# A change to a kernel

A Trainium2 kernel in Tile for eight cores. Each change is traced through the code before it is run; then its result is given, and at the end why.

## The inputs

From the reference program:

~~~python
kernel_name = 'mk_decoder_preln_d1_seqx_r2_d578eb'
~~~

The reference program's inputs, by name, type and shape, before any split over the cores:

~~~text
x: bfloat16 [8, 512, 512]
ctx_1024: bfloat16 [8, 512, 512]
L0_attn_W_attn: bfloat16 [512, 1536]
L0_attn_b_attn: bfloat16 [1536]
L0_attn_W_proj: bfloat16 [512, 512]
L0_attn_b_proj: bfloat16 [512]
L0_attn_q_gamma: bfloat16 [32]
L0_attn_q_beta: bfloat16 [32]
L0_attn_k_gamma: bfloat16 [32]
L0_attn_k_beta: bfloat16 [32]
L0_xattn_Wq: bfloat16 [512, 512]
L0_xattn_bq: bfloat16 [512]
L0_xattn_Wk: bfloat16 [512, 512]
L0_xattn_bk: bfloat16 [512]
L0_xattn_Wv: bfloat16 [512, 512]
L0_xattn_bv: bfloat16 [512]
L0_xattn_Wo: bfloat16 [512, 512]
L0_xattn_bo: bfloat16 [512]
L0_ffn_w_gate: bfloat16 [2048, 512]
L0_ffn_w_up: bfloat16 [2048, 512]
L0_ffn_w_down: bfloat16 [512, 2048]
~~~

## The kernel

This version passes the check below. Parts that the changes do not touch are left out, as marked.

~~~python
import contextlib
import concourse.bass as bass
import concourse.tile as tile
from concourse import mybir
DT = mybir.dt
F32, BF16, FP16 = DT.float32, DT.bfloat16, DT.float16
ALU = mybir.AluOpType
AF = mybir.ActivationFunctionType
AX = mybir.AxisListType
MESH = ("core_a", "core_b", "hbm")
P, T, D, H, HD, INNER = 128, 512, 512, 16, 32, 2048
NT = T // P
NC = D // P
UH = 4
NU = NT * H // UH
UT = H // UH
NCH = 8
EPS = 1e-5
NEG = -1e30
CAUSAL = -1e9
SCALE = HD ** -0.5
GROUPS = [list(range(8))]
# ... lines 23 to 30 left out
def kernel(tc, ins, outs):
    nc = tc.nc
    out = outs[0]
    V, S, G, PE = nc.vector, nc.scalar, nc.gpsimd, nc.tensor
    with contextlib.ExitStack() as es:
        cp = es.enter_context(tc.sbuf_pool(name="const", bufs=1))
        wp = es.enter_context(tc.sbuf_pool(name="work", bufs=2))
        sp = es.enter_context(tc.sbuf_pool(name="small", bufs=4))
        ps_o = es.enter_context(tc.psum_pool(name="ps_o", bufs=1))
        pro_stack = contextlib.ExitStack()
        pro = pro_stack.enter_context(tc.sbuf_pool(name="pro", bufs=1))
        ps_pro = pro_stack.enter_context(tc.psum_pool(name="ps_pro", bufs=7))
# ... lines 43 to 60 left out
        x_sb = cp.tile([P, NT, D], BF16, name="x_sb")
        xr = ins["x"][0].rearrange("(t p) d -> p t d", p=P)
        nc.sync.dma_start(out=x_sb[:, 0], in_=xr[:, 0])
        nc.sync.dma_start(out=x_sb[:, 1], in_=xr[:, 1])
        wattn = pro.tile([P, NC, 3 * D], BF16, name="wattn")
# ... lines 66 to 68 left out
        nc.sync.dma_start(out=x_sb[:, 2:4], in_=xr[:, 2:4])
        rvec = {}
        for n, w in (("L0_attn_b_attn", 3 * D), ("L0_attn_q_gamma", HD), ("L0_attn_q_beta", HD), ("L0_attn_k_gamma", HD),
                     ("L0_attn_k_beta", HD), ("L0_xattn_bk", D), ("L0_xattn_bv", D), ("L0_xattn_bq", D),
                     ("L0_attn_b_proj", D), ("L0_xattn_bo", D)):
            rvec[n] = (cp if n in ("L0_attn_b_proj", "L0_xattn_bo") else pro).tile([1, w], BF16, name="row" + n)
        small = list(rvec)
        def load_rows(names):
            for n in names:
                nc.sync.dma_start(out=rvec[n][:], in_=ins[n][:].unsqueeze(0))
# ... lines 79 to 82 left out
        for n in ("Wk", "Wv", "Wq", "Wo"):
            wT[n] = (pro if n in ("Wk", "Wv") else cp).tile([P, NC, D], BF16, name="wT" + n)
# ... lines 85 to 87 left out
        wproj = cp.tile([P, NC, D], BF16, name="wproj")
# ... lines 89 to 91 left out
        nc.sync.dma_start_transpose(out=wl[:, 0].rearrange("p (c o) -> p c o", c=NC), in_=ins["L0_ffn_w_gate"][:, :])
        nc.sync.dma_start_transpose(out=wl[:, 1].rearrange("p (c o) -> p c o", c=NC), in_=ins["L0_ffn_w_up"][:, :])
        nc.sync.dma_start_transpose(out=wl[:, 2].rearrange("p (c o) -> p c o", c=2), in_=ins["L0_ffn_w_down"][:, :])
        nc.sync.dma_start_transpose(out=wT["Wo"][:], in_=ins["L0_xattn_Wo"][:, :])
        def const(shape, dtype, name, value):
            t = cp.tile(shape, dtype, name=name)
            V.memset(t[:], value)
            return t
        neghalf = const([P, 1], F32, "neghalf", -0.5)
        eps_col = const([P, 1], F32, "eps_col", EPS)
        magic = const([P, 1], F32, "magic", -1536.0)
        ident = const([P, P], BF16, "ident", 0.0)
        G.affine_select(out=ident[:], in_=ident[:], compare_op=ALU.not_equal, fill=1.0, base=0, pattern=[[-1, P]], channel_multiplier=1)
        cmask = const([P, P], BF16, "cmask", 0.0)
        G.affine_select(out=cmask[:], in_=cmask[:], compare_op=ALU.is_ge, fill=CAUSAL, base=0, pattern=[[-1, P]], channel_multiplier=1)
        hmask = const([P, 4], F32, "hmask", 1.0)
        G.affine_select(out=hmask[:], in_=hmask[:], compare_op=ALU.is_ge, fill=0.0, base=0, pattern=[[-HD, 4]], channel_multiplier=1)
        G.affine_select(out=hmask[:], in_=hmask[:], compare_op=ALU.is_ge, fill=0.0, base=HD - 1, pattern=[[HD, 4]], channel_multiplier=-1)
        ones_row = const([1, P], BF16, "ones_row", 1.0)
        ones_bf = const([P, P], BF16, "ones_bf", 1.0)
        ones_f = const([P, P], F32, "ones_f", 1.0)
        blk = const([P, P], BF16, "blk", 1.0 / HD)
        V.tensor_tensor(blk[:].rearrange("p (a b) -> p a b", a=4), blk[:].rearrange("p (a b) -> p a b", a=4),
                        hmask[:].unsqueeze(2).to_broadcast([P, 4, HD]), ALU.mult)
        cen = cp.tile([P, P], BF16, name="cen")
        V.tensor_tensor(cen[:], ident[:], blk[:], ALU.subtract)
        nident = cp.tile([P, P], BF16, name="nident")
        V.tensor_scalar(nident[:], ident[:], -1.0, None, ALU.mult)
        ident16 = cp.tile([P, P], FP16, name="ident16")
        V.tensor_copy(ident16[:], ident[:])
        tgt = cp.tile([P, UH, 8], F32, name="tgt")
        for j in range(8):
            V.memset(tgt[:, :, j:j + 1], float(2 * (31 - j) - T))
        def transpose_tile(dst, src, n):
            for a in range(0, n, 4):
                pt = pm([P, 4, P], BF16)
                for c in range(4):
                    PE.transpose(pt[:, c], src[:, (a + c) * P:(a + c + 1) * P], ident[:])
                S.copy(dst[:, a:a + 4], pt[:])
        def transpose_q(dst, src, n):
            for a in range(0, n, 4):
                pt = pm([P, 4, P], FP16)
                for c in range(4):
                    PE.transpose(pt[:, c], src[:, (a + c) * P:(a + c + 1) * P], ident16[:])
# ... lines 136 to 158 stand in the diff
            pc0 = pm([P, 20])
            for j in range(lo, hi):
                if j < 8:
                    row = rvec["L0_attn_b_attn"][:, j * P:(j + 1) * P]
                elif j < 12:
                    n = ("q_gamma", "q_beta", "k_gamma", "k_beta")[j - 8]
                    rep = pro.tile([1, 4, HD], BF16, name="rep" + n)
                    V.tensor_copy(rep[:], rvec["L0_attn_" + n][:].unsqueeze(1).to_broadcast([1, 4, HD]))
                    row = rep[:].rearrange("p a b -> p (a b)")
                else:
                    row = rvec["L0_xattn_bk" if j < 16 else "L0_xattn_bq"][:, (j % 4) * P:(j % 4 + 1) * P]
                PE.matmul(pc0[:, j:j + 1], row, ones_row[0:1, 0:1], start=True, stop=True)
            V.tensor_copy(colf[:, lo:hi], pc0[:, lo:hi])
            for a, b in ((8, 10), (16, 20)):
                if lo <= a < hi:
                    V.tensor_scalar(colf[:, a:b], colf[:, a:b], SCALE, None, ALU.mult)
        qT = cp.tile([P, 4, T], BF16, name="qT")
        kpad = cp.tile([P, H, T], BF16, name="kpad")
        qk = {}
        def qk_mm(b):
            pq = pm([P, T])
            for c in range(NC):
                PE.matmul(pq[:], wattn[:, c, b * P:(b + 1) * P], hT[:, c], start=c == 0, stop=c == NC - 1)
            raw = pro.tile([P, T], BF16, name="qraw", bufs=2)
            V.tensor_scalar(raw[:], pq[:], colf[:, b:b + 1], None, ALU.add)
            qk[b] = raw
        def qk_cen(b):
            pc = pm([P, T])
            PE.matmul(pc[:], cen[:], qk[b][:], start=True, stop=True)
            sq = pro.tile([P, T], BF16, name="sq", bufs=2)
            S.activation(sq[:], pc[:], AF.Square)
            qk[b] = pc, sq
        def qk_var(b):
            pc, sq = qk[b]
            pv = pm([P, T])
            PE.matmul(pv[:], blk[:], sq[:], start=True, stop=True)
            rstd = pro.tile([P, T], F32, name="rstd", bufs=2)
            S.activation(rstd[:], pv[:], AF.Abs_reciprocal_sqrt, bias=eps_col[:])
            qk[b] = pc, rstd
        def qk_out(b):
            pc, rstd = qk.pop(b)
            j = 8 if b < 4 else 10
            qn = pro.tile([P, T], BF16, name="qn", bufs=2)
            V.scalar_tensor_tensor(qn[:], pc[:], colf[:, j:j + 1], rstd[:], ALU.mult, ALU.mult)
            if b < 4:
                V.tensor_scalar(qT[:, b], qn[:], colf[:, j + 1:j + 2], None, ALU.add)
            else:
                for r in range(4):
                    (V, G, G, V)[r].tensor_scalar(kpad[:, (b - 4) * 4 + r], qn[:], colf[:, j + 1:j + 2], hmask[:, r:r + 1], ALU.add, ALU.mult)
        vaug = cp.tile([P, NT, H, HD + 1], BF16, name="vaug")
        G.memset(vaug[:, :, :, HD:HD + 1], 1.0)
        xvaug = cp.tile([P, NT, H, HD + 1], BF16, name="xvaug")
        G.memset(xvaug[:, :, :, HD:HD + 1], 1.0)
        xkpad = cp.tile([P, H, T], BF16, name="xkpad")
        def values(dst, t, src, w, brow):
            pv = pm([P, D])
            for c in range(NC):
                PE.matmul(pv[:], src[:, c, t * P:(t + 1) * P], w[:, c], start=c == 0, stop=False)
            PE.matmul(pv[:], ones_row[:], brow, start=False, stop=True)
            S.copy(dst[:, t, :, 0:HD], pv[:].rearrange("p (h d) -> p h d", h=H))
        def v_self(t):
            values(vaug, t, hT, wattn[:, :, 2 * D:], rvec["L0_attn_b_attn"][:, 2 * D:])
        def v_ctx(t):
            values(xvaug, t, ctxT, wT["Wv"], rvec["L0_xattn_bv"][:])
        def k_ctx(b):
            pk = pm([P, T])
            for c in range(NC):
                PE.matmul(pk[:], wT["Wk"][:, c, b * P:(b + 1) * P], ctxT[:, c], start=c == 0, stop=c == NC - 1)
            kt = pro.tile([P, T], BF16, name="kt")
            S.activation(kt[:], pk[:], AF.Identity, bias=colf[:, 12 + b:13 + b])
            qk["c", b] = kt
        def k_ctx_pad(b):
            kt = qk.pop(("c", b))
            for r in range(4):
                V.tensor_scalar(xkpad[:, b * 4 + r], kt[:], hmask[:, r:r + 1], None, ALU.mult)
        wscale = cp.tile([P, 9], F32, name="wscale")
        wall = cp.tile([P, 8, 3, 1024], BF16, name="wall")
        parts = cp.tile([P, 4], F32, name="wparts")
        allp = cp.tile([P, 8, 4], F32, name="allp")
        V.memset(parts[:], 0.0)
        def w_abs(wi):
            junk = pro.tile([P, 1024], BF16, name="junk")
            S.activation(junk[:], wl[:, wi], AF.Abs, accum_out=parts[:, wi:wi + 1])
        def w_share():
            with tc.collective(replica_groups=GROUPS, shared_outs=[allp[:]], sems=1) as cc:
                cc.remote_dma_broadcast_einops(allp[:], parts[:], remote_sem=cc.sems[0], repeat="R p f -> S p R f")
                cc.wait_inc(cc.sems[0], 16, acquire=[allp[:]])
        def w_scale():
            tot = cp.tile([P, 4], F32, name="wtot")
            V.tensor_reduce(tot[:], allp[:].rearrange("p r f -> p f r"), AX.X, ALU.add)
            pt = pm([P, 4])
            PE.matmul(pt[:, 0:3], ones_f[:], tot[:, 0:3], start=True, stop=True)
            V.tensor_scalar(wscale[:, 0:3], pt[:, 0:3], 1.0 / (D * INNER), 1e-5, ALU.mult, ALU.max)
            V.tensor_scalar(wscale[:, 3:6], wscale[:, 0:3], 0.5, None, ALU.mult)
            V.tensor_scalar(wscale[:, 6:9], wscale[:, 0:3], -0.5, None, ALU.mult)
        def w_ternary(wi):
            neg = pro.tile([P, 1024], BF16, name="junk")
            V.tensor_scalar(neg[:], wl[:, wi], wscale[:, 6 + wi:7 + wi], None, ALU.is_lt)
            V.scalar_tensor_tensor(wl[:, wi], wl[:, wi], wscale[:, 3 + wi:4 + wi], neg[:], ALU.is_gt, ALU.subtract)
        def w_send():
            with tc.collective(replica_groups=GROUPS, shared_outs=[wall[:]], sems=1) as cc:
                cc.remote_dma_broadcast_einops(wall[:].rearrange("p r a b -> p r (a b)"), wl[:].rearrange("p a b -> p (a b)"),
                                               remote_sem=cc.sems[0], repeat="R p f -> S p R f")
                cc.wait_inc(cc.sems[0], 16, acquire=[wall[:]])
        x1s, xqs, x2s, osb, selfo = {}, {}, {}, {}, {}
# ... lines 264 to 272 stand in the diff
            transpose_tile(ov[key][:], o[:].rearrange("p h d -> p (h d)"), NC)
        def out_project(key, w, brow):
            pp = pm([P, D])
            for c in range(NC):
                PE.matmul(pp[:], ov[key][:, c], w[:, c], start=c == 0, stop=False)
            PE.matmul(pp[:], ones_row[:], brow[:], start=False, stop=True)
            ov[key] = pp
        sv = {}
        def self_smm(i, hs):
            nk = i + 1
            if hs[0] == 0:
                selfo[i] = wp.tile([P, H, HD], BF16, name="o"), sp.tile([P, H], F32, name="mx")
            s = pm([P, len(hs), nk * P])
            for e, h in enumerate(hs):
                PE.matmul(s[:, e], qT[:, h // 4, i * P:nk * P], kpad[:, h, 0:nk * P], start=True, stop=False)
                PE.matmul(s[:, e, i * P:nk * P], ident[:], cmask[:], start=False, stop=True)
            sv[i, hs[0]] = s
        def self_max(i, hs):
            g = len(hs)
            mx = selfo[i][1][:, hs[0]:hs[0] + g]
            V.tensor_reduce(mx, sv[i, hs[0]][:], AX.X, ALU.max)
            dg = wp.tile([P, 4, P], BF16, name="dg", bufs=4)
            if g == 1:
                G.tensor_scalar(dg[:, 0], ident[:], mx, -1.0, ALU.mult, ALU.mult)
            else:
                G.tensor_tensor(dg[:, 0:g], nident[:].unsqueeze(1).to_broadcast([P, g, P]), mx.unsqueeze(2).to_broadcast([P, g, P]), ALU.mult)
            sv[i, hs[0]] = dg
        def self_exp(i, hs):
            nk, n = i + 1, (i + 1) * len(hs)
            dg = sv[i, hs[0]]
            st = pd()
            for e, h in enumerate(hs):
                for j in range(nk):
                    o = st[:, e * nk + j]
                    PE.matmul(o, kpad[:, h, j * P:(j + 1) * P], qT[:, h // 4, i * P:nk * P], start=True, stop=False)
                    PE.matmul(o, ones_bf[:], dg[:, e], start=False, stop=j != i)
                    if j == i:
                        PE.matmul(o, cmask[:], ident[:], start=False, stop=True)
            pT = wp.tile([P, 4, P], BF16, name="pTs", bufs=3)
            S.activation(pT[:, 0:n], st[:, 0:n], AF.Exp)
            sv[i, hs[0]] = pT
        def self_pv(i, hs):
            pT = sv.pop((i, hs[0]))
            for e, h in enumerate(hs):
                for j in range(i + 1):
# ... lines 318 to 333 stand in the diff
            transpose_tile(h2T[:], sv[i][:], NC)
            sv[i] = h2T
        def self_q(i):
            xq = wp.tile([P, 4, P], BF16, name="xq", bufs=4)
            pq = pm([P, 4, P])
            for b in range(4):
                for c in range(NC):
                    PE.matmul(pq[:, b], wT["Wq"][:, c, b * P:(b + 1) * P], sv[i][:, c], start=c == 0, stop=c == NC - 1)
            for b in range(4):
                S.activation(xq[:, b], pq[:, b], AF.Identity, bias=colf[:, 16 + b:17 + b], scale=SCALE)
# ... lines 344 to 350 stand in the diff
        def scores(nm, n):
            bank = nm if mode[0] == "main" else "ea"[n % 2]
# ... lines 353 to 359 stand in the diff
                s = cv.pop(("a", n))
# ... lines 361 to 367 stand in the diff
                for r in range(3):
# ... lines 369 to 385 stand in the diff
            pen = fp.tile([P, T], BF16, name="pen", bufs=3)
            G.tensor_scalar(pen[:], sg[:], 1.0, NEG, ALU.add, ALU.mult)
            cv["pen", n] = pen
        def below_mask(n):
            PE.matmul(cv["b", n][:], ident[:], cv.pop(("pen", n))[:], start=False, stop=True, skip_group_check=True)
        def below_max(n):
            u, k = n // UH, n % UH
# ... lines 393 to 404 stand in the diff
            S.activation(lack[:], cv.pop(("e", n))[:], AF.Relu, bias=thr[u][:, k:k + 1], scale=-1.0)
            pen = fp.tile([P, T], BF16, name="pen2", bufs=3)
            G.tensor_scalar(pen[:], lack[:], NEG, negs[u][:, k, 0:1], ALU.mult, ALU.add)
            cv["pen2", n] = pen
        def attend_exp(n):
            h = n % H
            pen = cv.pop(("pen2", n))
            st = pd()
            for j in range(4):
                PE.matmul(st[:, j], xkpad[:, h, j * P:(j + 1) * P], xqs[n // H][:, h // 4], start=True, stop=False)
                PE.matmul(st[:, j], pen[:, j * P:(j + 1) * P], ident[:], start=False, stop=True)
            pT = fp.tile([P, 4, P], BF16, name="pT", bufs=3)
            S.activation(pT[:], st[:], AF.Exp)
            cv["pT", n] = pT
        def attend_pv(n):
            pT = cv.pop(("pT", n))
            for j in range(4):
# ... lines 422 to 455 stand in the diff
            fst[i][2] = qbT
            fst[i].append(fp.tile([P, INNER], F32, name="gu"))
            fst[i].append(sp.tile([P, 4], F32, name="gmax"))
        def ffn_gate(i, k):
            am, qbT = fst[i][1:3]
            pg = pm([P, 512])
            for c in range(NC):
                PE.matmul(pg[:], qbT[:, c], wall[:, 2 * k:2 * k + 2, 0, c * 256:(c + 1) * 256], start=c == 0, stop=c == NC - 1)
            th = fp.tile([P, 512], F32, name="th", bufs=2)
            S.activation(th[:], pg[:], AF.Tanh, scale=am[:, 2:3])
            if i == NT - 1:
                sg = fp.tile([P, 512], F32, name="sg", bufs=2)
                V.scalar_tensor_tensor(sg[:], th[:], 1.0, pg[:], ALU.add, ALU.mult)
                fst[i, k] = sg
                return
            gs = fp.tile([P, 512], F32, name="gs")
            S.activation(gs[:], pg[:], AF.Copy, scale=am[:, 2:3])
            sg = fp.tile([P, 512], F32, name="sg", bufs=2)
            G.tensor_scalar(th[:], th[:], 1.0, 1.0, ALU.mult, ALU.add)
            G.tensor_tensor(sg[:], th[:], gs[:], ALU.mult)
            fst[i, k] = sg
        def ffn_up(i, k):
            qbT = fst[i][2]
            pu = pm([P, 512])
            for c in range(NC):
# ... lines 481 to 504 stand in the diff
            if a == 0:
                fst[i][4] = pm([P, D])
            pd, gqT = fst[i][4], fst[i][3]
            for c in range(a, a + 4):
                PE.matmul(pd[:], gqT[:, c], wall[:, c // 2, 2, (c % 2) * 512:(c % 2) * 512 + 512], start=c == 0, stop=c == 15)
        def ffn_res(i):
            x3 = wp.tile([P, D + NT], BF16, name="x3")
            V.memset(x3[:, D:], 0.0)
            if i in misses:
                V.tensor_scalar(x3[:, D:], misses[i][:], 1.0, None, ALU.min)
            V.scalar_tensor_tensor(x3[:, 0:D], fst[i][4][:], fst[i][1][:, 2:3], fst[i][0][:], ALU.mult, ALU.add)
            fst[i] = x3
        def ffn_gather(i):
            gath = fp.tile([P, 8, D + NT], BF16, name="gath")
            with tc.collective(replica_groups=GROUPS, shared_outs=[gath[:]], sems=1) as cc:
                cc.remote_dma_broadcast_einops(gath[:], fst[i][:], remote_sem=cc.sems[0], repeat="R p f -> S p R f")
                cc.wait_inc(cc.sems[0], 16, acquire=[gath[:]])
            nc.sync.dma_start(out=outr[i], in_=gath[:, :, 0:D])
            fst[i] = gath
        misses = {}
        def count_misses():
            u = wp.tile([P, N], F32, name="missu")
            V.tensor_scalar(u[:], cnts[:], 0.5, (T - 48) / 2.0, ALU.mult, ALU.add)
            r = wp.tile([P, N], F32, name="missr")
            V.tensor_scalar(r[:], u[:], 12582912.0, None, ALU.add)
            V.tensor_scalar(r[:], r[:], -12582912.0, 0.0, ALU.add, ALU.max)
            V.tensor_scalar(r[:], r[:], 7.0, None, ALU.min)
            V.tensor_tensor(r[:], r[:], u[:], ALU.not_equal)
            bad = sp.tile([P, NT], F32, name="bad")
            V.tensor_reduce(bad[:], r[:].rearrange("p (i h) -> p i h", i=NT), AX.X, ALU.add)
            tot = pm([P, NT])
            PE.matmul(tot[:], ones_f[:], bad[:], start=True, stop=True)
            misses[NT - 1] = sp.tile([P, NT], F32, name="miss")
            V.tensor_copy(misses[NT - 1][:], tot[:])
        def redo_if_missed():
            flag = sp.tile([P, 1 + NT], F32, name="flag")
            V.tensor_reduce(flag[:, 1:], fst[NT - 1][:, :, D:].rearrange("p r i -> p i r"), AX.X, ALU.max)
            V.tensor_reduce(flag[:, 0:1], flag[:, 1:], AX.X, ALU.max)
            flagi = sp.tile([P, 1 + NT], DT.int32, name="flagi")
            V.tensor_copy(flagi[:], flag[:])
            misses.clear()
            missed = nc.values_load(flagi[0:1, 0:1], min_val=0, max_val=1)
            with tc.If(missed > 0):
                for i in range(NT):
                    here = nc.values_load(flagi[0:1, 1 + i:2 + i], min_val=0, max_val=1)
                    with tc.If(here > 0):
                        redo(i)
        def redo(i):
            for n in range(i * H, (i + 1) * H):
                scores("e", n)
                y = fp.tile([P, T], F32, name="gs")
                S.copy(y[:], cv.pop(("e", n))[:])
                t8 = fp.tile([P, 4, 8], F32, name="t8", bufs=2)
                for r in range(4):
                    V.max(t8[:, r], y[:])
                    V.match_replace(y[:], t8[:, r], y[:], NEG)
                V.tensor_scalar(y[:], y[:], 0.5 * NEG, NEG, ALU.is_gt, ALU.mult)
                V.tensor_scalar(t8[:, 0, 0:1], t8[:, 0, 0:1], -1.0, None, ALU.mult)
                pen = cv["pen2", n] = fp.tile([P, T], BF16, name="pen2", bufs=3)
# ... lines 564 to 583 stand in the diff
        def pat(slot, order, f):
            pev[slot].append((order, len(pev[slot]), f))
        for t, b in enumerate(B):
            pat(t, 4, lambda b=b: qk_mm(b))
            pat(t + 1, 3, lambda b=b: qk_cen(b))
            pat(t + 1, 6, lambda b=b: qk_var(b))
            pat(t + 2, 2, lambda b=b: qk_out(b))
        pat(1, 8, lambda: columns(12, 20))
        for b in range(4):
            pat(2 + 2 * b, 8, lambda b=b: k_ctx(b))
            pat(3 + 2 * b, 9, lambda b=b: k_ctx_pad(b))
        for t, slot in enumerate((7, 9, 11, 12)):
            pat(slot, 8, lambda t=t: v_self(t))
            pat(13 + t, 8, lambda t=t: v_ctx(t))
        for wi in range(3):
            pat(6 + wi, 9, lambda wi=wi: w_abs(wi))
            pat(14 + wi, 9, lambda wi=wi: w_ternary(wi))
        pat(10, 9.5, w_share)
        pat(13, 9, w_scale)
        pat(17, 9, w_send)
        for g, (ta, tb) in enumerate(((5, 10), (7, 10), (9, 11), (10, 12))):
            hs = tuple(range(4 * g, 4 * g + 4))
            pat(ta, 8.5, lambda hs=hs: self_smm(0, hs))
# ... lines 607 to 615 stand in the diff
        for _ in range(60):
            PE.matmul(warm[:], ones_bf[:], ones_bf[:], start=True, stop=True)
        ln1_stats(0)
        ln1_stats(1)
        ln1_out(0)
        ln1_stats(2)
        ln1_out(1)
        ln1_stats(3)
        ln1_out(2)
        ln1_out(3)
        columns(0, 12)
        for slot in pev:
            for _, _, f in sorted(slot, key=lambda e: e[:2]):
                f()
        mode[0] = "main"
        pro_stack.close()
# ... lines 632 to 644 stand in the diff
            sb = n + LB if n < N - UH else N + 1 + (n - N + UH) // 2
            at(sb, 5.5, lambda n=n: scores("b", n))
# ... lines 647 to 652 stand in the diff
            at(sa, 5, lambda n=n: scores("e", n))
# ... lines 654 to 660 stand in the diff
        for h in range(H):
            start[2, (h,)], start[3, (h,)] = 6 + h, 22 + h
        for h in range(0, H, 2):
# ... lines 664 to 685 stand in the diff
~~~

## The check

Each version is built for the chip and then run in the instruction-level simulator with its race detector on. The run must end, and the outputs must be finite and agree with the reference within bounds. A version can fail by a data race, a semaphore race, a deadlock, NaN or inf, wrong values, a read of memory that it has not written, or a refusal by the build. The simulator fills memory that was never written with NaN and refuses most reads of bytes that still belong to an earlier tile. Tile gives a tile its slot at its first write; tiles of one tag take their slots in the order in which the code first writes them, while other ready work may be reordered; a deadlock over slots is found when the kernel is built.

## Change 1, to the kernel above

~~~diff
--- before.py
+++ after.py
@@ -136,23 +136,29 @@
                 S.activation(dst[:, a:a + 4], pt[:], AF.Identity, bias=magic[:])
         hT = pro.tile([P, NC, T], BF16, name="hT")
         ln1 = {}
-        def ln_mean_var(src):
-            st = sp.tile([P, 6], F32, name="st")
-            V.bn_stats(st[:], src)
-            mv = sp.tile([P, 2], F32, name="mv")
-            V.bn_aggr(mv[:], st[:])
-            rs = sp.tile([P, 2], F32, name="rs")
-            V.tensor_scalar(rs[:, 0:1], mv[:, 1:2], EPS, None, ALU.add)
-            G.tensor_tensor(rs[:, 0:1], rs[:, 0:1], neghalf[:], ALU.pow)
-            return mv, rs
-        def ln_apply(eng, dst, src, mv, rs):
+        def ln_stats(src, into):
+            def stats():
+                into["st"] = sp.tile([P, 6], F32, name="st")
+                V.bn_stats(into["st"][:], src())
+            def aggr():
+                into["mv"] = sp.tile([P, 2], F32, name="mv")
+                V.bn_aggr(into["mv"][:], into["st"][:])
+            def power():
+                into["rs"] = sp.tile([P, 2], F32, name="rs")
+                V.tensor_scalar(into["rs"][:, 0:1], into["mv"][:, 1:2], EPS, None, ALU.add)
+                G.tensor_tensor(into["rs"][:, 0:1], into["rs"][:, 0:1], neghalf[:], ALU.pow)
+            return [stats, aggr, power]
+        def ln_apply(eng, dst, src, ln):
+            mv, rs = ln["mv"], ln["rs"]
             V.tensor_scalar(rs[:, 1:2], mv[:, 0:1], rs[:, 0:1], -1.0, ALU.mult, ALU.mult)
             eng.tensor_scalar(dst, src, rs[:, 0:1], rs[:, 1:2], ALU.mult, ALU.add)
         def ln1_stats(t):
-            ln1[t] = ln_mean_var(x_sb[:, t])
+            ln1[t] = {}
+            for f in ln_stats(lambda: x_sb[:, t], ln1[t]):
+                f()
         def ln1_out(t):
             h = wp.tile([P, D], BF16, name="h")
-            ln_apply(V, h[:], x_sb[:, t], *ln1[t])
+            ln_apply(V, h[:], x_sb[:, t], ln1[t])
             transpose_tile(hT[:, :, t * P:(t + 1) * P], h[:], NC)
         colf = cp.tile([P, 20], F32, name="colf")
         def columns(lo, hi):
@@ -264,9 +270,14 @@
         outr = out.rearrange("r (t p) d -> t p r d", p=P)
         obank = ps_o.tile([P, 3, UH, HD + 1], F32, name="obank")
         def normalize(o, o_ps):
-            rec = sp.tile([P, UH, 1], F32, name="rec")
-            V.reciprocal(rec[:], o_ps[:, :, HD:HD + 1])
-            V.tensor_tensor(o, o_ps[:, :, 0:HD], rec[:].to_broadcast([P, UH, HD]), ALU.mult)
+            r = []
+            def inverse():
+                r.append(sp.tile([P, UH, 1], F32, name="rec"))
+                V.reciprocal(r[0][:], o_ps[:, :, HD:HD + 1])
+            return [inverse, lambda: V.tensor_tensor(o(), o_ps[:, :, 0:HD], r[0][:].to_broadcast([P, UH, HD]), ALU.mult)]
+        def run(steps):
+            for f in steps:
+                f()
         ov = {}
         def out_transpose(key, o):
             ov[key] = wp.tile([P, NC, P], BF16, name="oT")
@@ -318,16 +329,16 @@
                     PE.matmul(obank[:, int(i == 1), h % UH], pT[:, e * (i + 1) + j], vaug[:, j, h], start=j == 0, stop=j == i)
         def self_norm(i, hs):
             h = hs[-1]
-            if h % UH == UH - 1:
-                normalize(selfo[i][0][:, h - UH + 1:h + 1], obank[:, int(i == 1)])
+            return normalize(lambda: selfo[i][0][:, h - UH + 1:h + 1], obank[:, int(i == 1)]) if h % UH == UH - 1 else []
         def self_ln(i):
-            x1 = wp.tile([P, D], F32, name="x1", bufs=4)
-            V.tensor_tensor(x1[:], ov["s", i][:], x_sb[:, i], ALU.add)
-            x1s[i] = x1
-            sv[i] = ln_mean_var(x1[:])
+            def add():
+                x1s[i] = wp.tile([P, D], F32, name="x1", bufs=4)
+                V.tensor_tensor(x1s[i][:], ov["s", i][:], x_sb[:, i], ALU.add)
+            ln = sv[i] = {}
+            return [add] + ln_stats(lambda: x1s[i][:], ln)
         def self_ln2(i):
             h2 = wp.tile([P, D], BF16, name="h")
-            ln_apply(G, h2[:], x1s[i][:], *sv[i])
+            ln_apply(G, h2[:], x1s[i][:], sv[i])
             sv[i] = h2
         def self_ln3(i):
             h2T = wp.tile([P, NC, P], BF16, name="h2T")
@@ -344,7 +355,7 @@
             xqs[i] = xq
         def self_steps(i):
             return [lambda: out_transpose(("s", i), selfo[i][0]), lambda: out_project(("s", i), wproj, rvec["L0_attn_b_proj"]),
-                    lambda: self_ln(i), lambda: self_ln2(i), lambda: self_ln3(i), lambda: self_q(i)]
+                    self_ln(i), lambda: self_ln2(i), lambda: self_ln3(i), lambda: self_q(i)]
         N = NT * H
         negs, y8s, thr, cands, tops, cv = {}, {}, {}, {}, {}, {}
         cnts = cp.tile([P, NT * H], F32, name="cnts")
@@ -353,7 +364,7 @@
             s = banks[bank].tile([P, T], F32, name=bank)
             PE.matmul(s[:], xqs[n // H][:, n % H // 4], xkpad[:, n % H], start=True, stop=True, skip_group_check=True)
             cv[nm, n] = s
-        def cand(n):
+        def cand(n, chains):
             ch, rounds = [], []
             if n < N:
                 cd = cv["cd", n] = fp.tile([P, NCH * 8], F32, name="cands", bufs=3)
@@ -361,7 +372,7 @@
                 for c in range(NCH):
                     ch.append(lambda c=c: V.max(cd[:, c * 8:(c + 1) * 8], s[:, c * (T // NCH):(c + 1) * (T // NCH)]))
             u, k = (n - 1) // UH, (n - 1) % UH
-            if n > 0:
+            if 0 < n <= N:
                 if k == 0:
                     tops[u] = fp.tile([P, UH, 3, 8], F32, name="tops", bufs=2)
                 pd = cv.pop(("cd", n - 1))
@@ -369,17 +380,30 @@
                     rounds.append(lambda r=r: V.max(tops[u][:, k, r], pd[:]))
                     if r < 2:
                         rounds.append(lambda r=r: V.match_replace(pd[:], tops[u][:, k, r], pd[:], NEG))
-            for j in range(NCH):
+                if k == UH - 1:
+                    rounds += pivots(u)
+            chains = [list(c) for c in chains]
+            j = 0
+            while j < max(len(ch), len(rounds)) or chains:
                 if j < len(rounds):
                     rounds[j]()
                 if j < len(ch):
                     ch[j]()
-            if n > 0 and k == UH - 1:
-                negs[u] = fp.tile([P, UH, 2], F32, name="negs", bufs=5)
-                hi = sp.tile([P, UH], F32, name="hi")
+                if chains and j > 0:
+                    c = chains.pop(0)
+                    c.pop(0)()
+                    if c:
+                        chains.append(c)
+                j += 1
+        def pivots(u):
+            hi = sp.tile([P, UH], F32, name="hi")
+            def above():
+                negs[u] = fp.tile([P, UH, 2], F32, name="negs", bufs=6)
                 V.tensor_scalar(hi[:], tops[u][:, :, 2, 7], -1.0 - 2.0 ** -20, None, ALU.mult)
-                V.tensor_scalar(negs[u][:, :, 0], tops[u][:, :, 0, 0], -1.0, None, ALU.mult)
+            def both():
                 V.scalar_tensor_tensor(negs[u][:, :, 1], tops[u][:, :, 2, 7], -1.0 + 2.0 ** -20, hi[:], ALU.mult, ALU.max)
+                G.tensor_scalar(negs[u][:, :, 0], tops[u][:, :, 0, 0], -1.0, None, ALU.mult)
+            return [above, both]
         def below_sign(n):
             sg = fp.tile([P, T], BF16, name="sgn", bufs=2)
             S.activation(sg[:], cv["b", n][:], AF.Sign, bias=negs[n // UH][:, n % UH, 1:2], accum_out=cnts[:, n:n + 1])
@@ -393,12 +417,14 @@
             if k == 0:
                 y8s[u] = fp.tile([P, UH, 8], F32, name="y8", bufs=2)
             V.max(y8s[u][:, k], cv.pop(("b", n))[:])
-            if k == UH - 1:
-                oh = wp.tile([P, UH, 8], F32, name="oh")
-                V.tensor_tensor(oh[:], cnts[:, u * UH:(u + 1) * UH].unsqueeze(2).to_broadcast([P, UH, 8]), tgt[:], ALU.is_equal)
-                V.tensor_tensor(oh[:], oh[:], y8s[u][:], ALU.mult)
+        def thresholds(u):
+            def equal():
+                cv["oh", u] = wp.tile([P, UH, 8], F32, name="oh")
+                V.tensor_tensor(cv["oh", u][:], cnts[:, u * UH:(u + 1) * UH].unsqueeze(2).to_broadcast([P, UH, 8]), tgt[:], ALU.is_equal)
+            def add():
                 thr[u] = sp.tile([P, UH], F32, name="thr")
-                V.tensor_reduce(thr[u][:], oh[:], AX.X, ALU.add)
+                V.tensor_reduce(thr[u][:], cv["oh", u][:], AX.X, ALU.add)
+            return [equal, lambda: V.tensor_tensor(cv["oh", u][:], cv["oh", u][:], y8s[u][:], ALU.mult), add]
         def attend_mask(n):
             u, k = n // UH, n % UH
             lack = fp.tile([P, T], BF16, name="lack", bufs=2)
@@ -422,34 +448,45 @@
                 PE.matmul(obank[:, 1 + n // UH % 2, n % UH], pT[:, j], xvaug[:, j, n % H], start=j == 0, stop=j == 3)
         def attend_norm(n):
             i, h = n // H, n % H
-            if h == 0:
-                osb[i] = wp.tile([P, H, HD], BF16, name="ox")
-            if n % UH == UH - 1:
-                normalize(osb[i][:, h - UH + 1:h + 1], obank[:, 1 + n // UH % 2])
+            def dst():
+                if h == UH - 1:
+                    osb[i] = wp.tile([P, H, HD], BF16, name="ox")
+                return osb[i][:, h - UH + 1:h + 1]
+            return normalize(dst, obank[:, 1 + n // UH % 2]) if h % UH == UH - 1 else []
         fst = {}
         def ffn_ln(i):
-            x2 = fp.tile([P, D], F32, name="x2", bufs=2)
-            V.tensor_tensor(x2[:], ov["x", i][:], x1s[i][:], ALU.add)
-            fst[i] = [x2, ln_mean_var(x2[:])]
+            def add():
+                fst[i] = [fp.tile([P, D], F32, name="x2", bufs=2), ln]
+                V.tensor_tensor(fst[i][0][:], ov["x", i][:], x1s[i][:], ALU.add)
+            ln = {}
+            return [add] + ln_stats(lambda: fst[i][0][:], ln)
         def ffn_ln2(i):
             h3 = fp.tile([P, D], F32, name="h3")
-            ln_apply(V if i == NT - 1 else G, h3[:], fst[i][0][:], *fst[i][1])
+            ln_apply(V if i == NT - 1 else G, h3[:], fst[i][0][:], fst[i][1])
             fst[i][1] = h3
         def ffn_quant(i):
-            h3 = fst[i][1]
-            am = sp.tile([P, 4], F32, name="am")
-            V.tensor_reduce(am[:, 0:1], h3[:], AX.X, ALU.max, apply_absolute_value=True)
-            V.tensor_scalar(am[:, 0:1], am[:, 0:1], 1e-5, 1.0 / 127, ALU.max, ALU.mult)
-            V.reciprocal(am[:, 1:2], am[:, 0:1])
-            V.tensor_scalar(am[:, 2:3], wscale[:, 0:1], am[:, 0:1], 0.5, ALU.mult, ALU.mult)
-            if i == NT - 1:
-                V.tensor_scalar(am[:, 3:4], wscale[:, 1:2], am[:, 0:1], am[:, 2:3], ALU.mult, ALU.mult)
-            else:
-                V.tensor_tensor(am[:, 3:4], wscale[:, 1:2], am[:, 0:1], ALU.mult)
-            q16 = fp.tile([P, D], FP16, name="q16")
-            (V if i == NT - 1 else G).tensor_scalar(q16[:], h3[:], am[:, 1:2], 1536.0, ALU.mult, ALU.add)
-            fst[i][1] = am
-            fst[i].append(q16)
+            def amax():
+                fst[i].append(sp.tile([P, 4], F32, name="am"))
+                V.tensor_reduce(fst[i][2][:, 0:1], fst[i][1][:], AX.X, ALU.max, apply_absolute_value=True)
+            def inverse():
+                am = fst[i][2]
+                V.reciprocal(am[:, 1:2], am[:, 0:1])
+            def floor():
+                am = fst[i][2]
+                V.tensor_scalar(am[:, 0:1], am[:, 0:1], 1e-5, 1.0 / 127, ALU.max, ALU.mult)
+            def dequant():
+                am = fst[i][2]
+                V.tensor_scalar(am[:, 2:3], wscale[:, 0:1], am[:, 0:1], 0.5, ALU.mult, ALU.mult)
+                if i < NT - 1:
+                    V.tensor_tensor(am[:, 3:4], wscale[:, 1:2], am[:, 0:1], ALU.mult)
+            def quant():
+                h3, am = fst[i][1:3]
+                if i == NT - 1:
+                    V.tensor_scalar(am[:, 3:4], wscale[:, 1:2], am[:, 0:1], am[:, 2:3], ALU.mult, ALU.mult)
+                q16 = fp.tile([P, D], FP16, name="q16")
+                (V if i == NT - 1 else G).tensor_scalar(q16[:], h3[:], am[:, 1:2], 1536.0, ALU.mult, ALU.add)
+                fst[i][1:] = [am, q16]
+            return [amax, floor, inverse, dequant, quant]
         def ffn_transpose(i):
             qbT = fp.tile([P, NC, P], BF16, name="qbT")
             transpose_q(qbT[:], fst[i][2][:], NC)
@@ -481,24 +518,32 @@
                 PE.matmul(pu[:], qbT[:, c], wall[:, 2 * k:2 * k + 2, 1, c * 256:(c + 1) * 256], start=c == 0, stop=c == NC - 1)
             fst[i, k] = fst[i, k], pu
         def ffn_glu(i, k):
-            sg, pu = fst[i, k]
-            am, gu = fst[i][1], fst[i][3]
-            V.scalar_tensor_tensor(gu[:, k * 512:(k + 1) * 512], pu[:], am[:, 3:4], sg[:], ALU.mult, ALU.mult)
-        def ffn_max(i, k):
-            V.tensor_reduce(fst[i][4][:, k:k + 1], fst[i][3][:, k * 512:(k + 1) * 512], AX.X, ALU.max, apply_absolute_value=True)
+            def mult():
+                sg, pu = fst[i, k]
+                am, gu = fst[i][1], fst[i][3]
+                V.scalar_tensor_tensor(gu[:, k * 512:(k + 1) * 512], pu[:], am[:, 3:4], sg[:], ALU.mult, ALU.mult)
+            def amax():
+                V.tensor_reduce(fst[i][4][:, k:k + 1], fst[i][3][:, k * 512:(k + 1) * 512], AX.X, ALU.max, apply_absolute_value=True)
+            return [mult, amax]
         def ffn_quant2(i):
-            gu, gmax = fst[i][3], fst[i][4]
-            am2 = sp.tile([P, 3], F32, name="am2")
-            V.tensor_reduce(am2[:, 0:1], gmax[:], AX.X, ALU.max)
-            V.tensor_scalar(am2[:, 0:1], am2[:, 0:1], 1e-5, 1.0 / 127, ALU.max, ALU.mult)
-            V.reciprocal(am2[:, 1:2], am2[:, 0:1])
-            V.tensor_tensor(am2[:, 2:3], wscale[:, 2:3], am2[:, 0:1], ALU.mult)
-            g16 = fp.tile([P, INNER], FP16, name="g16")
-            for k in range(4):
-                V.tensor_scalar(g16[:, k * 512:(k + 1) * 512], gu[:, k * 512:(k + 1) * 512], am2[:, 1:2], 1536.0, ALU.mult, ALU.add)
-            fst[i][1] = am2
-            fst[i][2] = g16
-            fst[i][3] = fp.tile([P, 16, P], BF16, name="gqT")
+            def amax():
+                fst[i][1] = sp.tile([P, 3], F32, name="am2")
+                V.tensor_reduce(fst[i][1][:, 0:1], fst[i][4][:], AX.X, ALU.max)
+            def floor():
+                am2 = fst[i][1]
+                V.tensor_scalar(am2[:, 0:1], am2[:, 0:1], 1e-5, 1.0 / 127, ALU.max, ALU.mult)
+            def inverse():
+                V.reciprocal(fst[i][1][:, 1:2], fst[i][1][:, 0:1])
+            def dequant():
+                am2 = fst[i][1]
+                V.tensor_tensor(am2[:, 2:3], wscale[:, 2:3], am2[:, 0:1], ALU.mult)
+                fst[i][2] = fp.tile([P, INNER], FP16, name="g16")
+            return [amax, floor, inverse, dequant]
+        def ffn_round2(i, k):
+            (V if i == NT - 1 else G).tensor_scalar(fst[i][2][:, k * 512:(k + 1) * 512], fst[i][3][:, k * 512:(k + 1) * 512],
+                                                    fst[i][1][:, 1:2], 1536.0, ALU.mult, ALU.add)
+            if k == 3:
+                fst[i][3] = fp.tile([P, 16, P], BF16, name="gqT")
         def ffn_transpose2(i, a):
             transpose_q(fst[i][3][:, a:a + 8], fst[i][2][:, a * P:(a + 8) * P], 8)
         def ffn_down(i, a):
@@ -564,20 +609,22 @@
                 V.tensor_scalar(pen[:], y[:], t8[:, 0, 0:1], None, ALU.add)
                 attend_exp(n)
                 attend_pv(n)
-                attend_norm(n)
+                run(attend_norm(n))
             for _, _, f in ffn_steps(i):
-                f()
+                run(f) if isinstance(f, list) else f()
         def ffn_steps(i):
             r = [(0, 50, lambda: out_transpose(("x", i), osb[i])), (1, 50, lambda: out_project(("x", i), wT["Wo"], rvec["L0_xattn_bo"])),
-                 (2, 19, lambda: ffn_ln(i)), (3, 19, lambda: ffn_ln2(i)), (4, 19, lambda: ffn_quant(i)), (5, 50, lambda: ffn_transpose(i))]
+                 (2, 0, ffn_ln(i)), (3, 19, lambda: ffn_ln2(i)), (4, 0, ffn_quant(i)), (5, 50, lambda: ffn_transpose(i))]
             for k in range(4):
                 r.append((6 + 2 * k, 20, lambda k=k: ffn_gate(i, k)))
                 r.append((7 + 2 * k, 20, lambda k=k: ffn_up(i, k)))
-                r.append((8 + 2 * k, 19, lambda k=k: ffn_glu(i, k)))
-                r.append((8 + 2 * k, 26, lambda k=k: ffn_max(i, k)))
-            r += [(15, 35, lambda: ffn_quant2(i)), (16, 50, lambda: ffn_transpose2(i, 0)), (17, 50, lambda: ffn_transpose2(i, 8))]
-            r += [(18 + a // 4, 20, lambda a=a: ffn_down(i, a)) for a in range(0, 16, 4)]
-            r += [(22, 19, lambda: ffn_res(i)), (23, 60, lambda: ffn_gather(i))]
+                r.append((8 + 2 * k, 0, ffn_glu(i, k)))
+            r.append((15, 0, ffn_quant2(i)))
+            for k in range(4):
+                r.append((15 + k // 2, 46 + k % 2, lambda k=k: ffn_round2(i, k)))
+            r += [(16, 50, lambda: ffn_transpose2(i, 0)), (17, 50, lambda: ffn_transpose2(i, 8))]
+            r += [(18 + a // 4 if i < 2 else 21, 20, lambda a=a: ffn_down(i, a)) for a in range(0, 16, 4)]
+            r += [(21, 46, lambda: ffn_res(i)), (22, 60, lambda: ffn_gather(i))]
             return r
         pev = [[] for _ in range(40)]
         B = (0, 4, 1, 5, 2, 6, 3, 7)
@@ -607,9 +654,9 @@
             pat(ta, 8.6, lambda hs=hs: self_max(0, hs))
             pat(tb, 8.7, lambda hs=hs: self_exp(0, hs))
             pat(tb + 1, 2, lambda hs=hs: self_pv(0, hs))
-            pat(tb + 1, 2, lambda hs=hs: self_norm(0, hs))
+            pat(tb + 1, 2, lambda hs=hs: run(self_norm(0, hs)))
         for j, f in enumerate(self_steps(0)):
-            pat(13 + j, 2.5, f)
+            pat(13 + j, 2.5, (lambda f=f: run(f)) if isinstance(f, list) else f)
         ms = es.enter_context(contextlib.ExitStack())
         ms.enter_context(tc.manual_schedule(engines={mybir.EngineType.PE, mybir.EngineType.Activation, mybir.EngineType.DVE, mybir.EngineType.Pool}))
         warm = pm([P, P])
@@ -632,13 +679,19 @@
         fp = es.enter_context(tc.sbuf_pool(name="ffn", bufs=1, reuse_waits="tile"))
         for nm, n in (("a", 1), ("b", 2), ("e", 1), ("d", 1), ("m", 2)):
             banks[nm] = es.enter_context(tc.psum_pool(name="ps_" + nm, bufs=n, reuse_waits="tile"))
-        LB, LA = 5, 10
+        LB, LA = 5, 11
         ev = [[] for _ in range(N + 60)]
+        chains = [[] for _ in ev]
         def at(slot, order, f):
-            ev[slot].append((order, len(ev[slot]), f))
+            if isinstance(f, list):
+                chains[slot].append(f)
+            else:
+                ev[slot].append((order, len(ev[slot]), f))
+        def play(slot):
+            at(slot, 16, lambda: cand(slot, chains[slot]))
+            for _, _, f in sorted(ev[slot], key=lambda e: e[:2]):
+                f()
         scores("a", 0)
-        for n in range(N + 1):
-            at(n, 16, lambda n=n: cand(n))
         for n in range(N):
             if n + 1 < N:
                 at(n, 31, lambda n=n: scores("a", n + 1))
@@ -647,6 +700,8 @@
             at(sb, 5.5, lambda n=n: below_sign(n))
             at(sb + 1, 4, lambda n=n: below_mask(n))
             at(sb + 1, 18, lambda n=n: below_max(n))
+            if n % UH == UH - 1:
+                at(sb + 2, 0, thresholds(n // UH))
             sa = n + LA
             if n >= N - 2 * UH:
                 sa = N + 3 + (n - N + 2 * UH) // 2
@@ -654,7 +709,8 @@
             at(sa, 5, lambda n=n: attend_mask(n))
             at(sa + 1, 6, lambda n=n: attend_exp(n))
             at(sa + 2, 7, lambda n=n: attend_pv(n))
-            at(sa + 2, 48, lambda n=n: attend_norm(n))
+            if n % UH == UH - 1:
+                at(sa + 3, 0, attend_norm(n))
             last = sa + 3
         at(N + 6, 0, count_misses)
         start = {}
@@ -664,22 +720,21 @@
             start[1, (h, h + 1)] = h // 2
         for (i, hs), t in start.items():
             at(t, 8, lambda i=i, hs=hs: self_smm(i, hs))
-            at(t, 36, lambda i=i, hs=hs: self_max(i, hs))
+            at(t, 47.5, lambda i=i, hs=hs: self_max(i, hs))
             at(t + 1, 34, lambda i=i, hs=hs: self_exp(i, hs))
             at(t + 2, 7.5, lambda i=i, hs=hs: self_pv(i, hs))
-            at(t + 2, 48, lambda i=i, hs=hs: self_norm(i, hs))
+            for order, f in zip((47, 48), self_norm(i, hs)):
+                at(t + 2, order, f)
             if hs[-1] == H - 1:
                 for j, f in enumerate(self_steps(i)):
-                    at(t + 2 + j, 19 if j in (2, 3) else 50, f)
+                    at(t + 2 + j, 19 if j == 3 else 50, f)
         for i in range(NT):
             for t, order, f in ffn_steps(i):
                 at(min(H * i + H - 1 + LA + 3, last) + t, order, f)
         for slot in range(N + 3):
-            for _, _, f in sorted(ev[slot], key=lambda e: e[:2]):
-                f()
+            play(slot)
         ms.close()
         mode[0] = "tail"
         for slot in range(N + 3, len(ev)):
-            for _, _, f in sorted(ev[slot], key=lambda e: e[:2]):
-                f()
+            play(slot)
         redo_if_missed()
~~~

### Trace

1. The hunks, in order.
 - `ln_stats` returns three closures (tags `st`, `mv`, `rs`).
 - `normalize` and `run`: two closures, tag `rec`, reading `obank`.
 - `self_norm` and `self_ln` return lists; `self_steps` calls `self_ln(i)` early.
 - `cand(n, chains)` also plays `pivots` (tags `hi`, `negs`, bufs 5 to 6) and steps of listed chains.
 - `thresholds` splits off from `below_max` (tags `oh`, `thr`, `y8`).
 - `attend_norm` returns a list (tag `ox`).
 - `ffn_ln`, `ffn_quant`, `ffn_glu`, `ffn_quant2` become lists; `ffn_round2` is new (tags `am`, `q16`, `am2`, `g16`, `gqT`).
 - `redo` and `ffn_steps`: `run`, new slots and orders.
 - Schedule: `LA` 10 to 11, `play`, `at` sorts lists into `chains`, `self_max` at 47.5, `attend_norm` at `sa + 3` inside `cand` (order 16).

2. Closures and names. `ln = sv[i] = {}` runs when the schedule is made, but other `sv` keys before `self_ln2(i)` are tuples, so nothing overwrites it. In `ffn_quant` the list goes [x2, h3] to [x2, h3, am], then `fst[i][1:] = [am, q16]`; `ffn_transpose` reads `fst[i][2]`, the q16. `ffn_round2` with k == 3 replaces `gu` by `gqT` at order 47 of slot base+16, ahead of `ffn_transpose2(i, 0)` at order 50. These names hold.

3. `cand` by hand. n = 0: eight `ch`, no rounds. n = 4: five rounds plus two pivots, 7 steps, all within j < 8. n = 64: `ch` is empty, seven steps, and `pivots(15)` plays. n = 65: j = 0 does nothing, and from j = 1 one chain step plays per trip until the lists are empty. `s` and `cd` are touched only for n < N. The Pool operand in `both` is SBUF (`tops`, `negs`), which Pool may access.

4. Are `negs` and `thr` ready for their readers? `pivots(u)` plays in slot 4u+4 and `below_sign(4u)` in 4u+5. `thresholds(u)` plays in slot 4u+10 and `attend_mask(4u)` in 4u+11. In the tail, u = 14 is in slot 66 against 67, and u = 15 in slot 68 against 69. `y8` (2 bufs) is first written in 4u+6 and last read in 4u+10. This closes.

5. Bank `m`, two buffers. With `self_max` at 47.5, slot 36 holds s36 (order 8) and pu36 (order 20); slot 37 takes s37 in place of s36, which was read at 47.5 of slot 36. `ffn_gate` at order 20 of slot 37 takes the place of pu36, read by `mult` at order 16 of slot 37. Slots 6 and 7 hold two s tiles each, read before the next slot. The `pd` of `ffn_down(0, 0)` lives over slots 47 to 50; the next tile to take its bank comes in slot 51, after `ffn_res` at 50. This closes.

6. `obank` halves. The tile has 3 × 4 × 33 × 4 = 1584 bytes, one bank. For u up to 12, `attend_pv` for group u writes half `1 + u % 2` in slots 4u+13 to 4u+16; the norm is in slot 4u+17, and group u+2 writes again from 4u+21; in the tail the slots lie closer together, in the same order. So values are not overwritten. But slot 4u+17 also holds `attend_pv(4u+4)` at order 7, writing the other half of the same bank, before the norm at order 16. The Trainium skill's page "PSUM — Partial Sum Buffer" states that two engines in one bank × quadrant collide whatever the address, so the norm's read has to be ordered after that write; Tile does so for same-bank pairs within a tensor. Vector therefore now waits, inside `cand`, for the PE's order-7 work of the same slot. In a plain slot, does the PE need anything from Vector later than order 16 before reaching order 7? `scores("b", n)` takes the buffer of b(n-2), whose `below_max` was at order 18 of the previous slot. No, so plain slots pass.

7. The compressed slots of `b`: `sb = ... N + 1 + (n - N + UH) // 2`. n = 59 gives 64. n = 60 gives 65 + 0 = 65, and n = 61 gives 65 + 1 // 2 = 65. So slot 65 first writes two `b` tiles at order 5.5, and the pool has 2 buffers (`("b", 2)`). b60 takes the buffer of b58, read by `below_max(58)` at order 18 of slot 64. b61 takes that of b59, whose `below_max(59)` stands at order 18 of slot 65, later in the code. The PE therefore stops at `scores("b", 61)` until Vector reaches order 18 of slot 65. Before the change Vector had nothing ahead of that point which needed PE work behind b61: the norm of group 12 stood in slot 63, at order 48.

8. What stands ahead of order 18 on Vector in slot 65 now? `at(sa + 3, 0, attend_norm(n))` with n = 51: 51 < 56, so sa = 62 and the chain is in slot 65. `cand(65, ...)` plays it at order 16, its first step being `V.reciprocal(r[0][:], o_ps[:, :, HD:HD + 1])` on `obank[:, 1]` (u = 12). On the PE, `attend_pv(52)` (sa = 63) is in slot 65 at order 7 and writes `obank[:, 2]`, the same bank, traced before the reciprocal.

9. Can either engine step past? Slot 65 is below N + 3 = 67, so `ms.close()` has not come, and `tc.manual_schedule` names both PE and DVE: each keeps the code's order. The cycle:
 - PE `scores("b", 61)` (5.5) waits for `below_max(59)` to release its buffer.
 - Vector `below_max(59)` (18) stands behind the reciprocal of group 12 (16).
 - The reciprocal waits for PE `attend_pv(52)` (7) through the bank.
 - `attend_pv(52)` stands behind `scores("b", 61)` on the PE.
 Could b61 use another buffer? b60 holds the other until `below_max(60)` in slot 66. No exit is found in the printed lines.

10. Remaining places. Slot 66 also holds two `b` tiles (62, 63), but its early Vector work is `thresholds(14)`, on SBUF only. `ffn_quant(2)` in slot 65 reads h3 from Pool, with no PE dependence. `x2` with 2 bufs holds ffn 2 and 3 at slot 75, ffn 1 having ended at 66. `negs` grows by 32 bytes per partition.

11. Weighing. The names, first writes and value lifetimes hold. The fault is the new place of the group-12 norm in slot 65, behind `attend_pv(52)` and ahead of `below_max(59)`, which closes a ring through one PSUM buffer and one PSUM bank. It does not depend on timing, and slot deadlocks are found when the kernel is built. The forecast is a deadlock; the remaining doubt is whether the same-bank ordering is drawn between the disjoint halves of `obank`.

Verdict before the run: it deadlocks (chance of passing: 13 in 100).

### Result

The version deadlocked.

~~~text
concourse.bass_interp.DeadlockException: Deadlock detected!
Tile a_5306 (needed by I-5307, InstMatmult from kernel.py::365) is waiting for a slot of tag 'a' (without tag= or offset=, a tile's tag is its name) of pool 'ps_a' (bufs=1); all of that tag's slots are held by a_5259.
Tile b_5153 (needed by I-5154, InstMatmult from kernel.py::365) is waiting for a slot of tag 'b' (without tag= or offset=, a tile's tag is its name) of pool 'ps_b' (bufs=2); all of that tag's slots are held by b_5101, b_5147.
If the tiles on a line above must be live at the same time, raise bufs= for their tag or give some of them another tag.
Core 0, ins I-5156, InstActivation from kernel.py::409 deadlocked waiting for instruction I-5154, InstMatmult from kernel.py::365 to complete in instruction I-5156
Core 0, ins I-5158, InstTensorScalarPtr from kernel.py::411 deadlocked waiting for instruction I-5156, InstActivation from kernel.py::409 to complete in instruction I-5158
Core 0, ins I-5160, InstMatmult from kernel.py::440 deadlocked waiting for instruction I-5154, InstMatmult from kernel.py::365 to start in instruction I-5160
Core 0, ins I-5161, InstMatmult from kernel.py::441 deadlocked waiting for instruction I-5160, InstMatmult from kernel.py::440 to start in instruction I-5161
Core 0, ins I-5162, InstMatmult from kernel.py::440 deadlocked waiting for instruction I-5161, InstMatmult from kernel.py::441 to start in instruction I-5162
Core 0, ins I-5163, InstMatmult from kernel.py::441 deadlocked waiting for instruction I-5161, InstMatmult from kernel.py::441 to start in instruction I-5163
Core 0, ins I-5163, InstMatmult from kernel.py::441 deadlocked waiting for instruction I-5162, InstMatmult from kernel.py::440 to start in instruction I-5163
Core 0, ins I-5164, InstMatmult from kernel.py::440 deadlocked waiting for instruction I-5161, InstMatmult from kernel.py::441 to start in instruction I-5164
[cut]
~~~

## Trying a fix

Steps 7 to 9 found this fault. The waiting tile b_5153 fits b61, and its holders b_5101 and b_5147 fit b59 and b60. I-5154 is then `scores("b", 61)`, and I-5160 belongs to the `attend_exp` queued behind it. `below_max` has to run ahead of `cand`, needing only `below_mask`.

~~~diff
--- before.py
+++ after.py
@@ -700,5 +700,5 @@
             at(sb, 5.5, lambda n=n: below_sign(n))
             at(sb + 1, 4, lambda n=n: below_mask(n))
-            at(sb + 1, 18, lambda n=n: below_max(n))
+            at(sb + 1, 15, lambda n=n: below_max(n))
             if n % UH == UH - 1:
                 at(sb + 2, 0, thresholds(n // UH))
~~~

In slot 65 `below_max(59)` needs only `below_mask(59)`, at order 4 ahead of the 5.5 stop, so b59 is released before Vector meets the reciprocal. Slot 66 gains the same order. `y8` still has at most two live tiles: u = 15 starts in slot 66 after u = 13 was read in slot 62. PSUM use stays at eight banks. The remaining risk is a second fault in the tail or the redo arms, which this deadlock could have hidden. Chance of passing: 83 in 100.

The patched version passed the check.

The pass confirms that running `below_max` at order 15 removes the deadlock; no second fault appeared in the simulator, and the patched version was not run on a chip. The patch cures the fault and keeps the whole change. It gives up the overlap in which `cand` could start on Vector before the slot's `below_mask` matmul had finished. Slot 66, with `below_max(60)` and `below_max(61)`, is covered by the same line. The reading of the ids as b59, b60 and b61 is an inference from their spacing and the order of the calls.

## Why change 1 failed

The rule that decides the case is the manual schedule's code order on PE and Vector, joined with Tile's ordering of two engines' accesses to one bank of a tensor, even where the halves of `obank` are disjoint. The message does not print the Vector edge; it follows from the code and that rule. Before the change, the norm of group 12 stood in slot 63 at order 48, ahead of `attend_pv(52)` in the code, so Vector's read of `obank` waited for no PE work behind `scores("b", 61)`.

On a chip. The build stops while the instructions are being ordered, so no program exists and nothing reaches a chip.

The trace in hindsight. The forecast was right, and by the right cause; steps 7 to 9 decided it. Step 11's doubt about the ordering between disjoint halves of `obank` is settled by the run. The patched version moves only `below_max` ahead of `cand`, leaves the norm and `attend_pv` where they were, and passes, so Vector had been held inside `cand`. In `cand` of slot 65 only the norm reads what the PE writes, and its own group's matmuls all stand before `scores("b", 61)`, so what held it is the write of `attend_pv(52)` to the other half.

The trace did not foresee the `a` line, which is likely downstream: in tail mode odd scores use bank `a`. Step 6 found the plain slots sound, and the ids in the message fit two `b` tiles first written in one slot.

To carry over. When a PSUM read is moved to a later hand-ordered slot, look for matmuls of that slot that write the same bank earlier in the code, then for slots where PE must first wait for a buffer that the reading engine frees later. Slots with two tiles of one tag need their own run by hand.
